# A change to a kernel

A Trainium2 kernel in raw Bass. Each change is traced through the code before it is run; then its result is given, and at the end why.

## The inputs

From the reference program:

~~~python
kernel_name = 'mk_conv_attn_hybrid_d2_conv_nhwc512_r2_369eb1'
~~~

The reference program's inputs, by name, type and shape:

~~~text
x: float32 [8, 32, 32, 256]
L0_conv_w_qkv: float32 [256, 768]
L0_conv_q_gamma: float32 [32]
L0_conv_q_beta: float32 [32]
L0_conv_k_gamma: float32 [32]
L0_conv_k_beta: float32 [32]
L1_attn_w_qkv: float32 [768, 256]
L1_attn_w_agg: float32 [256, 256]
L1_attn_b_agg: float32 [256]
L1_ffn_gate_weight: float32 [1, 256, 8]
L1_ffn_experts: float32 [8, 256, 256]
~~~

## The kernel

This version passes the check below. Parts that the changes do not touch are left out, as marked.

~~~python
import numpy as np
import concourse.bass as bass
from concourse import mybir
from contextlib import ExitStack
from dataclasses import dataclass, field
F32 = mybir.dt.float32
F32R = mybir.dt.float32r
I32 = mybir.dt.int32
U32 = mybir.dt.uint32
ALU = mybir.AluOpType
ACT = mybir.ActivationFunctionType
AX = mybir.AxisListType
P = 128
B = 8
N = 1024
C = 256
T = N // P
CH = C // P
H = 8
DH = C // H
HG = P // DH
G = H // HG
E = 8
M = N // E
GROUP = C // 32
BANK = 512
QB = 256
NQB = N // QB
BLOCK_UNITS = T
UNITS = G * NQB * BLOCK_UNITS
PAIRS = UNITS // 2
BLOCK_PAIRS = BLOCK_UNITS // 2
SINKHORN_ITERS = 8
LN_EPS = 1e-5
CLIP = 1e-6
PICKED = 6
LOOKAHEAD = 4
TILES = 2
PROBS = 4
DIRECT = 2
SHARED = 3
MAX_ROW = 3 * DH
RSQRT_SEED = 0x5F3759DF
SAFE_SCORE = 64.0
GROUPS = ((0, 5), (5, 7), (7, B))
def spread(steps, slots):
    rests = sum(x[1] for x in steps if x[0] == "rest")
    share = sum(WORK[x[0]] for x in steps if x[0] != "rest") / (slots - rests) or 1.0
    done, out = 0.0, [[] for _ in range(slots)]
    for x in steps:
        if x[0] == "rest":
            done += x[1]
        else:
            out[min(int(done + 1e-6), slots - 1)].append(x)
            done += WORK[x[0]] / share
    return out
def order(attend, front, store):
    store_part = {"agg", "store_stats", "store_rows", "z2T", "gate"}
    attend_part = {"resid"}
    steps = [("rest", 0.5), ("xT", 1, 0), ("xT", 0, 1), ("agg", 0), ("agg", 1), ("agg", 2), ("agg", 3),
             ("store_stats", 0), ("xT", 1, 1), ("xT", 0, 0), ("agg", 4), ("agg", 5), ("x_stats",), ("agg", 6),
             ("store_rows", 0), ("rest", 1), ("agg", 7), ("gmean",), ("store_rows", 1), ("store_rows", 2),
             ("gvar",), ("store_stats", 1), ("z2T", 0), ("store_rows", 3), ("z2T", 1), ("z2T", 2), ("z2T", 3),
             ("xn", 0), ("gate", 0), ("rest", 2), ("qk0", 0), ("gate", 1), ("store_rows", 4), ("qk0", 1), ("xn", 1),
             ("gate", 2), ("store_rows", 5), ("z2T", 4), ("rest", 1), ("store_rows", 6), ("qk0", 2), ("gate", 3),
             ("v0", 0), ("z2T", 5), ("z2T", 6), ("store_rows", 7), ("v0", 1), ("gate", 4), ("z2T", 7), ("gate", 5),
             ("resid", 0), ("qk0", 3), ("v0", 2), ("x_sum",), ("gate", 6), ("v0", 3), ("head_stats", 0), ("qk0", 4),
             ("resid", 1), ("v0", 4), ("qk0", 5), ("gate", 7), ("resid", 2), ("v0", 5), ("qk0", 6),
             ("head_scale", 0), ("resid", 3), ("resid", 4), ("v0", 6), ("qk0", 7), ("head_scale", 1), ("rest", 1),
             ("resid", 5), ("v0", 7), ("head_stats", 1), ("sumv",), ("head_scale", 2), ("qT", 1, 0), ("qT", 0, 0),
             ("rest", 1.25), ("resid", 6), ("resid", 7), ("head_scale", 3), ("rest", 1.5), ("qT", 1, 1), ("dots",),
             ("lin", 0), ("qT", 0, 1), ("lin", 1), ("lin", 2), ("lin", 3), ("rest", 1), ("front_stats", 0),
             ("rest", 2.25), ("lin", 4), ("lin", 5), ("lin", 6), ("lin", 7), ("front_stats", 1), ("front_rows", 0),
             ("front_rows", 1), ("front_rows", 2), ("rest", 1), ("front_rows", 3), ("rest", 0.25), ("zT", 1, 0),
             ("zT", 0, 0), ("front_rows", 4), ("proj", 0, 0), ("proj", 1, 0), ("square", 0, 0), ("proj", 2, 0),
             ("norms", 0, 0), ("square", 1, 0), ("front_rows", 5), ("front_rows", 6), ("front_rows", 7),
             ("proj", 3, 0), ("norms", 1, 0), ("square", 2, 0), ("zT", 0, 1), ("zT", 1, 1), ("norms", 2, 0),
             ("square", 3, 0), ("proj", 0, 1), ("proj", 1, 1), ("rest", 0.5), ("norms", 3, 0), ("square", 0, 1),
             ("v", 0), ("norms", 0, 1), ("square", 1, 1), ("v", 1), ("norms", 1, 1), ("proj", 2, 1), ("v", 2),
             ("square", 2, 1), ("proj", 3, 1), ("norms", 2, 1), ("square", 3, 1), ("v", 3), ("norms", 3, 1),
             ("rest", 2)]
    wanted = {"store": store, "attend": attend, "front": front, "rest": attend and front}
    part = {k: "store" for k in store_part} | {k: "attend" for k in attend_part} | {"rest": "rest"}
    return [x for x in steps if wanted[part.get(x[0], "front")]]
def first_order():
    steps = [x for x in order(False, True, False) if x[0] not in ("zT", "proj", "v", "square", "norms")]
    rows = [steps.index(("front_rows", t)) for t in range(T)]
    head, tail = steps[:rows[0]], [("front_rows", t) for t in range(T)]
    head.insert(head.index(("gvar",)) + 1, ("center",))
    at = head.index(("sumv",)) + 1
    head[at:at] = [("weights_T", i) for i in range(2 * CH)] + [("bias",)]
    assert steps[rows[0]:] == tail
    early = [*tail[:4], ("zT", 0, 0), ("zT", 1, 0), tail[4], ("proj", 0, 0), tail[5], ("proj", 1, 0), tail[6], tail[7],
             ("zT", 0, 1), ("zT", 1, 1), ("copy_queries", 0), ("proj", 0, 1), ("proj", 1, 1), ("copy_queries", 1),
             ("v", 0), ("v", 1), ("v", 2), ("v", 3),
             ("proj", 2, 0), ("proj", 3, 0), ("proj", 2, 1), ("proj", 3, 1)]
    squares = [x for j, h in ((2, 0), (3, 0), (2, 1), (3, 1), (0, 0), (1, 0), (0, 1), (1, 1))
               for x in (("square", j, h), ("norms", j, h))]
    return head + early, squares
@dataclass(eq=False)
class Routing:
    groups: tuple
    def __post_init__(self):
        self.duos = [(g, e, tuple(range(b, min(b + TILES, stop)))) for g, (first, stop) in enumerate(self.groups)
                     for e in range(E) for b in range(first, stop, TILES)]
        self.duos_per_expert = [-(-(stop - first) // TILES) for first, stop in self.groups]
    def size(self, g):
        return self.groups[g][1] - self.groups[g][0]
    def scaled(self, g, it):
        return 5 * it + g * (5 * SINKHORN_ITERS + 1)
    def topped(self, g):
        return g * 3 * (M // 8)
    def same_batches_before(self, d):
        g, e, _ = self.duos[d]
        return d - self.duos_per_expert[g] if e else None
    def sinkhorn(self, g, first=0, stop=SINKHORN_ITERS):
        return [(kind, g, it) for it in range(first, stop) for kind in ("sums", "col_scale", "row_sums", "row_scale")]
    def selection(self, g):
        return [("rank", g)] + [("top", g, r, k) for r in range(M // 8) for k in range(3)] + [("lists", g), ("choose", g)]
    def experts(self, *groups):
        mine = [d for d, (g, _, _) in enumerate(self.duos) if g in groups]
        steps = [("pick", d) for d in mine[:LOOKAHEAD]]
        for i, d in enumerate(mine):
            steps.append(("turn", d))
            if i:
                steps += [("expert", d - 1), ("put", d - 1)]
            steps += [("pick", x) for x in mine[i + LOOKAHEAD:i + LOOKAHEAD + 1]]
        return steps + [("expert", mine[-1]), ("put", mine[-1])]
WORK = {"agg": 1.1, "store_stats": 0.5, "store_rows": 0.22, "z2T": 0.4, "gate": 0.4, "xT": 0.6, "x_stats": 0.4,
        "gmean": 0.3, "gvar": 0.21, "xn": 0.8, "x_sum": 0.2, "resid": 0.0, "qk0": 1.8, "v0": 0.9,
        "head_stats": 0.28, "head_scale": 0.8, "sumv": 0.9, "dots": 3.5, "qT": 0.5, "lin": 1.1, "front_stats": 0.5,
        "front_rows": 0.1, "zT": 0.9, "proj": 1.8, "v": 1.8, "square": 0, "copy_queries": 0, "center": 0, "weights_T": 0, "bias": 0, "norms": 0.5, "bound_rows": 0.5,
        "bound": 0.3}
BANKLESS = {"store_stats", "store_rows", "front_stats", "front_rows", "x_stats", "xn", "x_sum", "resid", "head_stats",
            "head_scale", "square", "copy_queries", "center", "bound_rows", "col_scale", "row_sums", "row_scale", "top", "pick", "put"}
def bank_uses(slots, freed_scores):
    uses, times, turn = {}, [0] * (SHARED + 4), 0
    for n, slot in enumerate(slots):
        for s in slot:
            if s[1][0] not in BANKLESS:
                i = turn % (SHARED + 4 if n >= freed_scores else SHARED)
                uses[s] = i, times[i]
                times[i] += 1
                turn += 1
    return uses
def hybrid_kernel(nc, x, w0, q_gamma, q_beta, k_gamma, k_beta, w1, wagg, bagg, wgate, wexp, out):
    tokens = nc.dram_tensor("tokens_scratch", (B * N, 2 * C), F32).ap()
    logits_d = nc.dram_tensor("logits_scratch", (B, P, T * E), F32).ap()
    x_v = x.rearrange("b h w c -> b (h w) c").rearrange("b (t p) c -> b p t c", p=P)
    out_v = out.rearrange("b h w c -> b (h w) c").rearrange("b (t p) c -> b p t c", p=P)
    out_rows = out.rearrange("b h w c -> (b h w) c")
    tok_v = tokens.rearrange("(b t p) c -> b p t c", p=P, t=T)
    with ExitStack() as ctx:
        def sb(name, shape, dt=F32):
            return ctx.enter_context(nc.sbuf_tensor(name, shape, dt))
        ident = sb("ident", [P, P])
        ones = sb("ones", [P, P])
        gn_mean = sb("gn_mean", [P, P])
        head_mask = sb("head_mask", [P, P])
        head_ones = sb("head_ones", [P, P], F32R)
        w0_sb = sb("w0_sb", [P, CH, 3 * C])
        w1T = sb("w1T", [P, CH, 3 * C])
        waggT = sb("waggT", [P, CH, C])
        bias = sb("bias", [P, C])
        gate_w = sb("gate_w", [P, CH, E])
        gb = sb("gb", [P, 4])
        flip = sb("flip", [P, P])
        first_token = sb("first_token", [P, B], I32)
        first_token_f = sb("first_token_f", [P, B])
        x_sb = sb("x_sb", [P, T, C])
        w0_in = ctx.enter_context(nc.semaphore("w0_in"))
        build_setup(nc, locals())
        phase = ExitStack()
        with phase:
            build_attention(nc, phase, locals())
def build_setup(nc, env):
    ident, ones, gn_mean, head_mask = env["ident"], env["ones"], env["gn_mean"], env["head_mask"]
    flip, first_token = env["flip"], env["first_token"]
    with ExitStack() as ctx:
        def sem(name):
            return ctx.enter_context(nc.semaphore(name))
        filled, constants, x_in = sem("filled"), sem("constants"), sem("x_in")
        activated, masks_ready = sem("activated"), sem("masks_ready")
        block = ctx.enter_context(nc.Block())
        @block.sync
        def _(sp):
            sp.dma_start(env["x_sb"][:, :, :], env["x_v"][0, :, :, :]).then_inc(x_in, 16)
            sp.dma_start(env["w0_sb"][:, :, :], env["w0"].rearrange("(c p) n -> p c n", p=P)).then_inc(env["w0_in"], 16)
            sp.wait_ge(x_in, 16)
        @block.gpsimd
        def _(pool):
            pool.memset(ident[:, :], 0.0).then_inc(filled, 1)
            pool.memset(ones[:, :], 1.0).then_inc(filled, 1)
            pool.memset(gn_mean[:, :], 1.0 / GROUP).then_inc(filled, 1)
            pool.memset(head_mask[:, :], 1.0 / N).then_inc(filled, 1)
            pool.memset(flip[:, :], 0.0).then_inc(filled, 1)
            pool.wait_ge(filled, 5)
            pool.affine_select(out=ident[:, :], in_=ident[:, :], compare_op=ALU.not_equal, fill=1.0,
                               base=0, pattern=[[-1, P]], channel_multiplier=1).then_inc(constants, 1)
            for n, (mat, width) in enumerate(((gn_mean, GROUP), (head_mask, DH))):
                blocks = P // width
                view = mat[:, :].rearrange("p (g w) -> p g w", w=width)
                pool.affine_select(out=view, in_=view, compare_op=ALU.is_ge, fill=0.0, base=0,
                                   pattern=[[-width, blocks], [0, width]],
                                   channel_multiplier=1).then_inc(constants, 1)
                pool.wait_ge(constants, 2 + 2 * n)
                pool.affine_select(out=view, in_=view, compare_op=ALU.is_ge, fill=0.0, base=width - 1,
                                   pattern=[[width, blocks], [0, width]],
                                   channel_multiplier=-1).then_inc(constants, 1)
            pool.affine_select(out=flip[:, :], in_=flip[:, :], compare_op=ALU.not_equal, fill=1.0,
                               base=1 - P, pattern=[[1, P]], channel_multiplier=1).then_inc(constants, 1)
            pool.iota(first_token[:, :], pattern=[[N, B]], base=0, channel_multiplier=0).then_inc(constants, 1)
            pool.wait_ge(constants, 7)
        @block.scalar
        def _(act):
            act.wait_ge(filled, 2)
            act.activation(env["gb"][:, 0:1], ones[:, 0:1], ACT.Copy).then_inc(activated, 1)
            act.wait_ge(activated, 1)
        @block.vector
        def _(dve):
            dve.wait_ge(constants, 7)
            dve.tensor_scalar(env["head_ones"][:, :], head_mask[:, :], float(N), None, ALU.mult).then_inc(masks_ready, 1)
            dve.tensor_copy(env["first_token_f"][:, :], first_token[:, :]).then_inc(masks_ready, 1)
            dve.wait_ge(masks_ready, 2)
class Chain:
    def __init__(self, engine, done):
        self.engine, self.done, self.count = engine, done, 0
    def __call__(self, instruction):
        instruction.then_inc(self.done, 1)
        self.count += 1
        self.engine.wait_ge(self.done, self.count)
def rsqrt(pool, link, v, y, half):
    link(pool.tensor_scalar(y.bitcast(I32), v.bitcast(I32), -0.5, float(RSQRT_SEED), ALU.mult, ALU.add))
    for _ in range(3):
        link(pool.tensor_tensor(half, y, y, ALU.mult))
        link(pool.tensor_tensor(half, half, v, ALU.mult))
        link(pool.tensor_scalar(half, half, -0.5, 1.5, ALU.mult, ALU.add))
        link(pool.tensor_tensor(y, y, half, ALU.mult))
def build_attention(nc, ctx, env):
    def sb(name, shape, dt=F32):
        return ctx.enter_context(nc.sbuf_tensor(name, shape, dt))
    key_stack = sb("key_stack", [P, H, N], F32R)
    query_stack = sb("query_stack", [P, H, N], F32R)
    hi = sb("hi", [P, 4, N])
    lo = sb("lo", [P, 4, N])
# ... lines 246 to 272 left out
    qk0 = lo[:, :, :].rearrange("p j n -> p (j n)").rearrange("p (t n) -> p t n", n=2 * C)
    sumv_sb = hi[:, 3, 0:C]
    x_sum, dots_sb = (hi[:, 3, C * i:C * (i + 1)].rearrange("p (c n) -> p c n", c=CH) for i in (1, 2))
    bn6 = sb("bn6", [P, T, 6])
    mv = sb("mv", [P, T, 2])
    bn_x = sb("bn_x", [P, 2 * CH, 6])
    mv_x = sb("mv_x", [P, CH, 2])
    small = sb("small", [P, 8, CH])
    ss = sb("ss", [P, T, 2 * H])
    hr = sb("hr", [P, T, 2 * H])
    hh = sb("hh", [P, T, 2 * H])
    ln_v = sb("ln_v", [P, T])
    ln_r = sb("ln_r", [P, T])
    ln_h = sb("ln_h", [P, T])
    ln_b = sb("ln_b", [P, T])
    max2 = probs[:, 0, 0:2 * HG * T].rearrange("p (n a) -> p n a", a=2)
    max1 = probs[:, 1, 0:HG * T]
    max_rows = probs[0:HG * T, 2, 0:P]
    logits_sb = gates[:, 0, :, :].rearrange("p t e -> p (t e)")
    picked = [m.rearrange("p a n -> p (a n)").rearrange("p (i j n) -> p i j n", i=2, j=TILES)[:, i]
              for m in (chan[:, :, :], x_sb[:, :, :]) for i in range(2)]
    picked += [m.rearrange("p (j n) -> p j n", j=TILES)
               for m in (hi[:, 1, :], v_all[:, G, :, :].rearrange("p t n -> p (t n)"))]
    picked_T = hi[:, 0, :].rearrange("p (i c n) -> p i c n", i=2, c=CH)
    best_f, lists = work[:, 0:M], work[:, M:3 * M]
    from_first, chosen_f = work[:, 3 * M:3 * M + B * E], work[:, 3 * M + B * E:4 * M]
    expert_w = lo[:, :, :].rearrange("p j n -> p (j n)").rearrange("p (e c n) -> p e c n", e=E, c=CH)
    score_ps = [ctx.enter_context(nc.psum_tensor(f"scores{i}", [P, HG * QB], F32)) for i in range(2)]
    acc_ps = ctx.enter_context(nc.psum_tensor("acc", [P, BANK], F32))
    shared_ps = [ctx.enter_context(nc.psum_tensor(f"shared{i}", [P, BANK], F32)) for i in range(SHARED)]
    w1_nat = probs[:, 0:2, :].rearrange("p i n -> p (i n)")[:, 0:6 * C].rearrange("p (o n) -> p o n", n=C)
    wagg_nat = probs[:, 2, 0:CH * C].rearrange("p (o n) -> p o n", n=C)
    bagg_row = probs[0:1, 3, 0:C]
    head_sum = work[:, 0:CH * 2 * H].rearrange("p (c h) -> p c h", c=CH)
    names = ("x_loaded to_turn_in small_in first_keys_in0 first_keys_in1 group_copied0 group_copied1 v_copied1 max_row_in0 max_row_in1 tokens_out z_out0 z_out1 "
             "gates_in expert_w_in scaled topped chosen "
             "logits_out full0 full1 full2 full3 full4 full5 full6 read0 read1 read2 read3 read4 read5 read6 scores_ready exp_done weighed mean_ready dev_ready "
             "channel_r_ready xn_ready x_sum_ready squared squares_summed head_v_ready head_r_ready "
             "head_scaled last_heads_scaled dots_ready z_ready hi_ready moments_ready row_r_ready pool_done "
             "stats_ready x_stats_ready z2_ready maxima_ready resid_ready dve_done one_row_in summed "
             "blocks_done acc_copied norm_squared bound_ready shift_known attn_ready recip_ready").split()
    sems = {n: ctx.enter_context(nc.semaphore(n)) for n in names}
    nums = sorted(s.num for s in sems.values())
    assert nums == list(range(nums[0], nums[-1] + 1))
    first_queries_in = [ctx.enter_context(nc.semaphore(f"first_queries_in{h}")) for h in range(2)]
    picked_in, scattered = ([[ctx.enter_context(nc.semaphore(f"{n}{again}_{i}")) for i in range(PICKED)]
                             for again in range(2)] for n in ("picked_in", "scattered"))
    env = dict(env)
    env.update(locals())
    def ended():
        nc.all_engine_barrier()
        nc.gpsimd.sem_clear(range(nums[0], nums[-1] + 1))
        nc.all_engine_barrier()
    ended()
    routing = Routing(GROUPS)
    segments = [Segment(front=0)] + [Segment(attend=b, front=b + 1 if b + 1 < B else None, store=b - 1 if b else None)
                                     for b in range(B)] + [Segment(store=B - 1, last=True)]
    add_routing(routing, segments)
    build_segments(nc, env, segments, routing, first_x_loaded=True, shifted_by_max=False)
    ended()
    needs_shift = nc.values_load(shifted[0:1, 0:1], min_val=0, max_val=1)
    with nc.If(needs_shift > 0):
        with nc.Fori(0, B) as b:
            build_segments(nc, env, [Segment(front=b)], None, first_x_loaded=False, shifted_by_max=True)
            ended()
            build_shift(nc, env)
            ended()
            build_segments(nc, env, [Segment(attend=b), Segment(store=b)], None, first_x_loaded=False,
                           shifted_by_max=True)
            ended()
        routing = Routing(((0, B),))
        steps = routing.sinkhorn(0) + routing.selection(0) + routing.experts(0)
        build_segments(nc, env, [Segment(chains=[(0, 1, steps)])], routing, first_x_loaded=False, shifted_by_max=True)
        ended()
def copy_half(eng, env, tensor, half, copied):
    hi, lo = env["hi"], env["lo"]
    stack, j, parts = {"query": (env["query_stack"], 0, (hi, hi, lo)), "key": (env["key_stack"], 1, (hi, lo, hi))}[tensor]
    tokens = slice(N // 2 * half, N // 2 * (half + 1))
    for r in range(HG):
        for quarter, part in enumerate(parts):
            eng.dma_start(stack[DH * quarter:DH * (quarter + 1), r, tokens].bitcast(F32),
                          part[DH * r:DH * (r + 1), j, tokens]).then_inc(copied, 16)
def copy_group(sp, env, g):
    hi, lo, query_stack, key_stack, s = (env[k] for k in ("hi", "lo", "query_stack", "key_stack", "sems"))
    for r in range(HG):
        h, src = HG * g + r, slice(DH * r, DH * (r + 1))
        for quarter, q_part, k_part in ((0, hi, hi), (1, hi, lo), (2, lo, hi)):
            dst = slice(DH * quarter, DH * (quarter + 1))
            sp.dma_start(query_stack[dst, h, :].bitcast(F32), q_part[src, 2 * g, :]) \
              .then_inc(s[f"group_copied{g}"], 16)
            sp.dma_start(key_stack[dst, h, :].bitcast(F32), k_part[src, 2 * g + 1, :]) \
              .then_inc(s[f"group_copied{g}"], 16)
STACK_DMAS = 6 * HG * 16
HALF_DMAS = 3 * HG * 16
def build_shift(nc, env):
    s, ident, ones = env["sems"], env["ident"], env["ones"]
    query_stack, key_stack, max2, max1, max_rows, shared_ps = (
        env[k] for k in ("query_stack", "key_stack", "max2", "max1", "max_rows", "shared_ps"))
    TILES = HG * T * 2
    USES = TILES + 1
    def full(eng, k):
        eng.wait_ge(s[f"full{k % 2}"], k // 2 + 1)
        return shared_ps[k % 2]
    with nc.Block() as block:
        @block.sync
        def _(sp):
            copy_group(sp, env, 1)
            sp.dma_start(key_stack[MAX_ROW:MAX_ROW + 1, :, :].bitcast(F32).rearrange("p h (c n) -> p (h c) n", n=P),
                         ones[MAX_ROW:MAX_ROW + 1, :].unsqueeze(1).to_broadcast([1, H * N // P, P])) \
              .then_inc(s["one_row_in"], 16)
            sp.wait_ge(s["one_row_in"], 16)
            for g in range(G):
                k = g * USES + TILES
                sp.wait_ge(s[f"read{k % 2}"], k // 2 + 1)
                sp.dma_start(query_stack[MAX_ROW:MAX_ROW + 1, HG * g:HG * (g + 1), :].bitcast(F32),
                             max_rows[:, :]).then_inc(s[f"max_row_in{g}"], 16)
                sp.wait_ge(s[f"max_row_in{g}"], 16)
        @block.tensor
        def _(pe):
            pe.wait_ge(s["group_copied1"], STACK_DMAS)
            for g in range(G):
                for n in range(USES):
                    k = g * USES + n
                    r, qt, kh = n // (2 * T), n // 2 % T, n % 2
                    if k >= 2:
                        pe.wait_ge(s[f"read{k % 2}"], k // 2)
                    if n < TILES:
                        last = pe.matmul(shared_ps[k % 2][:, :],
                                         query_stack[0:MAX_ROW, HG * g + r, P * qt:P * (qt + 1)],
                                         key_stack[0:MAX_ROW, HG * g + r, BANK * kh:BANK * (kh + 1)],
                                         start=True, stop=True)
                    else:
                        pe.wait_ge(s["maxima_ready"], g + 1)
                        last = pe.transpose(shared_ps[k % 2][0:HG * T, 0:P], max1[:, :], ident[:, :])
                    last.then_inc(s[f"full{k % 2}"], 1)
        @block.vector
        def _(dve):
            for g in range(G):
                for n in range(USES):
                    k = g * USES + n
                    if n < TILES:
                        ps = full(dve, k)
                        dve.tensor_reduce(max2[:, n // 2, n % 2:n % 2 + 1], ps[:, :], AX.X, ALU.max) \
                           .then_inc(s[f"read{k % 2}"], 1)
                        continue
                    for j in (k - 2, k - 1):
                        dve.wait_ge(s[f"read{j % 2}"], j // 2 + 1)
                    dve.tensor_reduce(max1[:, :], max2[:, :, :], AX.X, ALU.max).then_inc(s["maxima_ready"], 1)
        @block.scalar
        def _(act):
            for g in range(G):
                k = g * USES + TILES
                if g:
                    act.wait_ge(s["max_row_in0"], 16)
                ps = full(act, k)
                act.activation(max_rows.bitcast(F32R), ps[0:HG * T, 0:P], ACT.Copy, scale=-1.0) \
                   .then_inc(s[f"read{k % 2}"], 1)
        @block.gpsimd
        def _(pool):
            for g in range(G):
                pool.wait_ge(s[f"max_row_in{g}"], 16)
@dataclass(eq=False)
class Segment:
    front: object = None
    attend: object = None
    store: object = None
    last: bool = False
    fronts: int = 0
    attends: int = 0
    stores: int = 0
    scaled_before: int = 0
    scaled_last_before: int = 0
    pool_quarters: int = 0
    chains: list = field(default_factory=list)
    base_slots: int = 0
    early: list = field(default_factory=list)
    tail_slots: int = 1
    earlier_front: object = None
    projections: list = field(default_factory=list)
    squares: list = field(default_factory=list)
    deferred: list = field(default_factory=list)
    def has(self, part):
        return {"front": self.front, "attend": self.attend, "store": self.store}[part] is not None
    @property
    def groups(self):
        return self.attends + self.has("attend")
@dataclass(eq=False)
class Slot:
    pair: object
    steps: list
    @property
    def halves(self):
        middle = (len(self.steps) + 1) // 2
        return self.steps[:middle], self.steps[middle:]
def spaced(routing, g, first, apart):
    return [(first + apart * it, first + apart * it + 0.5 * apart, routing.sinkhorn(g, it, it + 1))
            for it in range(SINKHORN_ITERS)]
def add_routing(routing, segments):
    plan = {5: spaced(routing, 0, 19.75, 1.5),
            6: [(5.5, 31.0, routing.selection(0))],
            7: [(11.25, 31, routing.experts(0)[:80]), *spaced(routing, 1, 15.25, 1.3),
                (25.0, PAIRS, routing.selection(1)[:34])],
            8: [(0.5, 7.5, routing.experts(0)[80:]), (3.75, 11.5, routing.selection(1)[34:]),
                (11, 28, routing.experts(1)), *spaced(routing, 2, 10, 0.6),
                (15.25, 29.0, routing.selection(2)), (27.5, 40, routing.experts(2))]}
    _, squares = first_order()
    segments[0].deferred = squares
    segments[1].chains = [(0.5, 16, squares, segments[0])]
    for k, chains in plan.items():
        segments[k + 1].chains = chains
    segments[-1].tail_slots = 40
    early = [("agg", 0), ("agg", 1), ("agg", 2), ("agg", 3), ("store_stats", 0), ("store_rows", 0),
             ("store_rows", 1), ("z2T", 0), ("store_rows", 2), ("z2T", 1), ("store_rows", 3), ("z2T", 2),
             ("gate", 0), ("z2T", 3), ("gate", 1), ("gate", 2), ("gate", 3)]
    segments[-1].early = early
    segments[-2].chains.append((25.50, 32.00, early, segments[-1]))
    segments[-2].base_slots, segments[-1].base_slots = 15, 9
def merged(seg, slots):
    placed = [(k + i / len(slot), 0, (seg, x)) for k, slot in enumerate(slots) for i, x in enumerate(slot)]
    for n, (first, stop, steps, *of) in enumerate(seg.chains):
        placed += [(first + (stop - first) * i / len(steps), n + 1, (of[0] if of else seg, x))
                   for i, x in enumerate(steps)]
    out = [[] for _ in slots]
    for at, _, x in sorted(placed, key=lambda p: p[:2]):
        out[int(at)].append(x)
    return out
def lay_out(segments, shifted_by_max):
    fronts = attends = stores = scaled = scaled_last = 0
    earlier_front = None
    plan = []
    for seg in segments:
        seg.fronts, seg.attends, seg.stores = fronts, attends, stores
        seg.scaled_before, seg.scaled_last_before = scaled, scaled_last
        seg.earlier_front = earlier_front
        seg.pool_quarters = 3 if seg.has("attend") else 2
        steps = order(seg.has("attend"), seg.has("front"), seg.has("store"))
        if seg.deferred:
            steps = sum(first_order(), [])
        steps = [x for x in steps if x not in seg.early]
        if shifted_by_max:
            steps = [x for x in steps if x[0] not in ("square", "norms")]
        elif seg.last:
            steps = [("bound_rows",), *steps, ("bound",)]
        seg.projections, seg.squares = ([x[1:] for x in steps if x[0] == kind] for kind in ("proj", "square"))
        steps = [x for x in steps if x not in seg.deferred]
        dealt = (PAIRS if seg.has("front") else PAIRS // 2) if seg.has("attend") else 1
        dealt = seg.base_slots or dealt
        dealt = spread(steps, dealt) + [[]] * ((PAIRS if seg.has("attend") else seg.tail_slots) - dealt)
        for k, slot in enumerate(merged(seg, dealt)):
            plan.append(Slot(PAIRS * attends + k if seg.has("attend") else None, slot))
        if seg.has("front"):
            fronts += 1
            scaled += seg.pool_quarters
            scaled_last += 4 - seg.pool_quarters
            earlier_front = seg
        attends += seg.has("attend")
        stores += seg.has("store")
    return plan
def build_segments(nc, env, segments, routing, first_x_loaded, shifted_by_max):
    s = env["sems"]
    plan = lay_out(segments, shifted_by_max)
    stack = slice(0, MAX_ROW + shifted_by_max)
    pairs = sum(slot.pair is not None for slot in plan)
    units = 2 * pairs
    freed_scores = len(plan) - segments[-1].tail_slots if segments[-1].last else len(plan)
    use = bank_uses([slot.steps for slot in plan], freed_scores)
    (key_stack, query_stack, hi, lo, v_all, x_sb, chan, rows, lin_out, resid, attn_T, probs, squares,
     qT, z2T, qk0, dots_sb, sumv_sb, x_sum, bn6, bn_x, mv, mv_x, small, ss, hr, hh, ln_v, ln_r, ln_h, ln_b,
     prob_sum, acc_sb, head_ones, norm_sq, norm_max, pair_max, bound, shifted, logits_sb, score_ps, acc_ps,
     shared_ps) = (env[k] for k in (
        "key_stack query_stack hi lo v_all x_sb chan rows lin_out resid attn_T probs squares "
        "qT z2T qk0 dots_sb sumv_sb x_sum bn6 bn_x mv mv_x small ss hr hh ln_v ln_r ln_h ln_b "
        "prob_sum acc_sb head_ones norm_sq norm_max pair_max bound shifted logits_sb score_ps acc_ps "
        "shared_ps").split())
    ident, ones, gn_mean, head_mask, w0_sb, w1T, waggT, bias, gate_w, gb = (env[k] for k in (
        "ident ones gn_mean head_mask w0_sb w1T waggT bias gate_w gb").split())
    (gates, col, col_r, row, row_r, slot_token, slot_gate, work, picked, picked_T, best, best_f, best_i, lists,
     from_first, chosen_f, expert_w, flip, first_token_f, tokens, out_rows) = (env[k] for k in (
        "gates col col_r row row_r slot_token slot_gate work picked picked_T best best_f best_i lists from_first "
        "chosen_f expert_w flip first_token_f tokens out_rows").split())
    x_preloaded = int(first_x_loaded)
    all_fronts = sum(seg.has("front") for seg in segments)
    all_attends = sum(seg.has("attend") for seg in segments)
    all_stores = sum(seg.has("store") for seg in segments)
    added = T - 1 - DIRECT
    first_front = next((seg for seg in segments if seg.deferred), None)
    first_queries_in = env["first_queries_in"]
    last_front = next((seg for seg in reversed(segments) if seg.has("front")), None)
    store_of = {seg.store: seg for seg in segments if seg.has("store") and not shifted_by_max}
    home = {x: seg for slot in plan for seg, x in slot.steps if routing}
    def await_copied(eng, fronts):
        if first_front and fronts:
            for h in range(2):
                eng.wait_ge(s[f"first_keys_in{h}"], HALF_DMAS)
                eng.wait_ge(first_queries_in[h], HALF_DMAS)
            fronts -= 1
        await_count(eng, "group_copied0", STACK_DMAS * fronts)
    def direct(blk):
        return bool(segments[-1].last) and blk // (G * NQB) == all_attends - 1
    def projected(seg, j, h):
        return 8 * seg.fronts + seg.projections.index((j, h)) + 1
    def bank(seg, step):
        i, nth = use[seg, step]
        n = i - SHARED
        return shared_ps[i] if n < 0 else score_ps[n // 2][:, BANK * (n % 2):BANK * (n % 2 + 1)], i, nth
    def await_full(eng, seg, *step):
        ps, i, nth = bank(seg, step)
        eng.wait_ge(s[f"full{i}"], nth + 1)
        return ps
    def read(instruction, seg, *step):
        instruction.then_inc(s[f"read{bank(seg, step)[1]}"], 1)
    def await_read(eng, seg, *step):
        _, i, nth = bank(seg, step)
        eng.wait_ge(s[f"read{i}"], nth + 1)
    def await_count(eng, name, count):
        if count:
            eng.wait_ge(s[name], count)
    picked_in, scattered = (env[k][shifted_by_max] for k in ("picked_in", "scattered"))
    def group_gates(g):
        return gates[:, routing.groups[g][0]:routing.groups[g][1]]
    def gates_by_tile(g):
        return work[:, 0:T * E * routing.size(g)].rearrange("p (t k b e) -> p t k b e", t=T // 2, k=2, e=E)
    def picked_before(d):
        return 16 * sum(len(routing.duos[n][2]) for n in range((d - 1) % PICKED, d, PICKED))
    def await_scattered(eng, d):
        eng.wait_ge(scattered[d % PICKED], picked_before(d + 1))
    def await_tiles_free(eng):
        if last_front:
            for t in range(T - 2, T):
                await_read(eng, last_front, "lin", t)
            for k in range(T // 2 - 2, T // 2):
                await_read(eng, last_front, "v", k)
    def await_small(eng):
        if first_front:
            eng.wait_ge(s["small_in"], 16 * (1 + 4 * HG))
    def await_hi_free(eng):
        await_copied(eng, all_fronts)
    def scale_heads(eng, seg, quarter):
        for t in range(T // 4 * quarter, T // 4 * (quarter + 1)):
            await_read(eng, seg, "qk0", t)
            view = qk0[:, t, :].rearrange("p (h d) -> p h d", d=DH)
            last = eng.tensor_tensor(view, view, hr[:, t, :].unsqueeze(2).to_broadcast([P, 2 * H, DH]), ALU.mult)
        return last
    with nc.Block() as block:
        @block.sync
        def _(sp):
            if first_front:
                sp.dma_start(env["w1_nat"], env["w1"].rearrange("(c p) n -> p c n", p=P)).then_inc(s["to_turn_in"], 16)
                sp.dma_start(env["wagg_nat"], env["wagg"].rearrange("(c p) n -> p c n", p=P)) \
                  .then_inc(s["to_turn_in"], 16)
                sp.dma_start(env["bagg_row"], env["bagg"].rearrange("(a n) -> a n", a=1)).then_inc(s["to_turn_in"], 16)
                sp.dma_start(gate_w[:, :, :], env["wgate"][0, :, :].rearrange("(c p) n -> p c n", p=P)) \
                  .then_inc(s["small_in"], 16)
                for col, v in enumerate(("q_gamma", "q_beta", "k_gamma", "k_beta")):
                    for r in range(HG):
                        sp.dma_start(gb[DH * r:DH * (r + 1), col:col + 1],
                                     env[v].rearrange("(n a) -> n a", a=1)).then_inc(s["small_in"], 16)
            if routing and not all_attends:
                sp.dma_start(gates[:, :, :, :].rearrange("p b t e -> p b (t e)"),
                             env["logits_d"].rearrange("b p n -> p b n")).then_inc(s["gates_in"], 16)
            if not first_x_loaded and all_fronts:
                sp.dma_start(x_sb[:, :, :], env["x_v"][segments[0].front, :, :, :]).then_inc(s["x_loaded"], 16)
            for n, seg in enumerate(segments):
                if seg.has("attend"):
                    await_count(sp, "weighed", UNITS * seg.attends)
                    if seg.earlier_front:
                        for h in range(2):
                            for j in range(2, 4):
                                await_read(sp, seg.earlier_front, "proj", j, h)
                    copy_group(sp, env, 1)
                    if seg.earlier_front:
                        for k in range(T // 2 - 2, T // 2):
                            await_read(sp, seg.earlier_front, "v", k)
                    sp.dma_start(v_all[:, G - 1, :, :], v_all[:, G, :, :]).then_inc(s["v_copied1"], 16)
                if routing and not seg.has("front") and (seg.has("attend") or not all_attends):
                    await_count(sp, "group_copied1", STACK_DMAS * all_attends)
                    sp.dma_start(expert_w, env["wexp"].rearrange("e (c p) o -> p e c o", p=P)) \
                      .then_inc(s["expert_w_in"], 16)
                if seg.has("store"):
                    for h in range(2):
                        part = slice(T // 2 * h, T // 2 * (h + 1))
                        await_read(sp, seg, "agg", part.stop - 2)
                        await_read(sp, seg, "agg", part.stop - 1)
                        sp.dma_start(env["out_v"][seg.store, :, part, :], resid[:, part, :]) \
                          .then_inc(s["tokens_out"], 16)
                        sp.dma_start(env["tok_v"][seg.store, :, part, 0:C], resid[:, part, :]) \
                          .then_inc(s["tokens_out"], 16)
                    for h in range(2):
                        part = slice(T // 2 * h, T // 2 * (h + 1))
                        sp.wait_ge(s["z2_ready"], T * seg.stores + part.stop)
                        sp.dma_start(env["tok_v"][seg.store, :, part, C:2 * C], rows[:, part, :]) \
                          .then_inc(s[f"z_out{h}"], 16)
                    if shifted_by_max:
                        for t in range(T - 2, T):
                            await_read(sp, seg, "gate", t)
                        sp.dma_start(env["logits_d"][seg.store, :, :], logits_sb[:, :]).then_inc(s["logits_out"], 16)
                if seg.has("front"):
                    if n + 1 < len(segments) and segments[n + 1].has("front"):
                        for t in range(T - 2, T):
                            await_read(sp, seg, "lin", t)
                        sp.dma_start(x_sb[:, :, :], env["x_v"][segments[n + 1].front, :, :, :]) \
                          .then_inc(s["x_loaded"], 16)
                    if seg.has("attend"):
                        sp.wait_ge(s["weighed"], UNITS * seg.attends + UNITS // 2)
                    for h in range(2):
# ... lines 678 to 695 left out
            def front_of(a):
                return next((seg for seg in segments if seg.has("front")
                             and seg.fronts == a - 1 + segments[0].has("front")), None)
# ... lines 699 to 739 left out
            def total(blk):
                pe.wait_ge(s["summed"], 2 * added * (blk + 1))
                for r in range(HG):
                    last = pe.matmul(acc_ps[DH * r:DH * (r + 1), QB:2 * QB], ones[:, 0:DH],
                                     prob_sum[:, QB * r:QB * (r + 1)], start=False, stop=True,
                                     skip_group_check=True, tile_position=(0, DH * r))
                last.then_inc(s["blocks_done"], 1)
            def transposes(ps, *blocks):
                for j, m in enumerate(blocks):
                    last = pe.transpose(ps[:, P * j:P * (j + 1)], m, ident[:, :])
                return last
            def product(out, pairs):
                for j, (stationary, moving) in enumerate(pairs):
                    last = pe.matmul(out, stationary, moving, start=j == 0, stop=j == len(pairs) - 1)
                return last
# ... lines 755 to 912 left out
            def layer_norm(src, t, moments):
                act.wait_ge(s["row_r_ready"], moments + t // (T // 2) + 1)
                return act.activation(rows[:, t, :], src[:, t, :], ACT.Identity,
                                      bias=ln_b[:, t:t + 1], scale=ln_r[:, t:t + 1])
# ... lines 917 to 993 left out
            def copy_acc(blk):
                act.wait_ge(s["blocks_done"], blk + 1)
                await_count(act, "attn_ready", blk)
                act.activation(acc_sb[:, :], acc_ps[:, :], ACT.Copy) \
                   .then_inc(s["acc_copied"], 1)
            def exponential(u):
                act.wait_ge(s["scores_ready"], u + 1)
                if u >= PROBS:
                    v = u - PROBS
                    act.wait_ge(s["weighed"], v + 1)
                    act.wait_ge(s["summed"], 2 * (added * (v // T) + min(max(v % T, 1), added)))
                act.activation(probs[:, u % PROBS, :], score_ps[u % 2][:, :], ACT.Exp, scale=DH ** -0.5) \
                   .then_inc(s["exp_done"], 1)
# ... lines 1007 to 1025 left out
            def divide(blk):
                a, g, qb = blk // (G * NQB), blk % (G * NQB) // NQB, blk % NQB
                if direct(blk):
                    return
                pool.wait_ge(s["recip_ready"], blk + 1)
                if a and blk % (G * NQB) == 0:
                    storing = next(seg for seg in segments if seg.has("store") and seg.stores == a - 1)
                    for t in range(T - 2, T):
                        await_read(pool, storing, "agg", t)
                pool.tensor_tensor(attn_T[:, g, QB * qb:QB * (qb + 1)], acc_sb[:, 0:QB],
                                   acc_sb[:, QB:2 * QB], ALU.mult).then_inc(s["attn_ready"], 1)
            def negative_product(out, a, b):
                link(pool.tensor_tensor(out, a, b, ALU.mult))
                link(pool.tensor_scalar(out, out, -1.0, None, ALU.mult))
            def row_deviations(h, n):
                part = slice(T // 2 * h, T // 2 * (h + 1))
                pool.wait_ge(s["moments_ready"], n + 1)
                link(pool.tensor_scalar(ln_v[:, part], mv[:, part, 1], LN_EPS, None, ALU.add))
                rsqrt(pool, link, ln_v[:, part], ln_r[:, part], ln_h[:, part])
                negative_product(ln_b[:, part], mv[:, part, 0], ln_r[:, part])
                pool.sem_inc(s["row_r_ready"], 1)
# ... lines 1047 to 1125 left out
            def statistics(src, t):
                dve.bn_stats(bn6[:, t, :], src[:, t, :]).then_inc(s["stats_ready"], 1)
            def add_tokens(seg, st, target, source):
                kind, t = st
                ps = await_full(dve, seg, *st)
                read(dve.tensor_tensor(target[:, t, :], ps[:, 0:C], source[:, t, :], ALU.add), seg, *st)
                if t % (T // 2):
                    await_read(dve, seg, kind, t - 1)
                    statistics(target, t - 1)
            def moments(seg, kind, src, h, n):
                part = range(T // 2 * h, T // 2 * (h + 1))
                await_read(dve, seg, kind, part.stop - 1)
                statistics(src, part.stop - 1)
                dve.wait_ge(s["stats_ready"], T // 2 * (n + 1))
                for t in part:
                    last = dve.bn_aggr(mv[:, t, :], bn6[:, t, :])
                last.then_inc(s["moments_ready"], 1)
            def row_deviations(h, n):
                part = slice(T // 2 * h, T // 2 * (h + 1))
                v, y, half = ln_v[:, part], ln_r[:, part], ln_h[:, part]
                dve.wait_ge(s["moments_ready"], n + 1)
                link(dve.tensor_scalar(v, mv[:, part, 1], LN_EPS, None, ALU.add))
                link(dve.tensor_scalar(y.bitcast(I32), v.bitcast(I32), -0.5, float(RSQRT_SEED), ALU.mult, ALU.add))
                for _ in range(3):
                    link(dve.tensor_tensor(half, y, y, ALU.mult))
                    link(dve.scalar_tensor_tensor(out=half, in0=half, scalar=-0.5, in1=v, op0=ALU.mult, op1=ALU.mult))
                    link(dve.scalar_tensor_tensor(out=y, in0=half, scalar=1.5, in1=y, op0=ALU.add, op1=ALU.mult))
                dve.scalar_tensor_tensor(out=ln_b[:, part], in0=mv[:, part, 0], scalar=-1.0, in1=y, op0=ALU.mult,
                                         op1=ALU.mult).then_inc(s["row_r_ready"], 1)
# ... lines 1155 to 1368 left out
            def of(g, m):
                return m[:, routing.groups[g][0]:routing.groups[g][1]]
# ... lines 1371 to 1412 left out
_INS = ['x', 'L0_conv_w_qkv', 'L0_conv_q_gamma', 'L0_conv_q_beta', 'L0_conv_k_gamma', 'L0_conv_k_beta',
        'L1_attn_w_qkv', 'L1_attn_w_agg', 'L1_attn_b_agg', 'L1_ffn_gate_weight', 'L1_ffn_experts']
_OUTS = [((8, 32, 32, 256), 'float32')]
def kernel(**inputs):
# ... lines 1417 to 1422 left out
    for name in _INS:
        a = _np.ascontiguousarray(inputs[name])
        arrays[f"in_{name}_dram"] = a
        args.append(nc.dram_tensor(f"in_{name}_dram", a.shape, _mybir.dt.from_np(a.dtype), kind="ExternalInput").ap())
    for i, (shape, dtype) in enumerate(_OUTS):
        dt = _mybir.dt.from_np(_np.dtype(dtype))
        args.append(nc.dram_tensor(f"out_{i}_dram", shape, dt, kind="ExternalOutput").ap())
# ... lines 1430 to 1433 left out
~~~

## The check

Each version is built for the chip and then run in the instruction-level simulator with its race detector on. The run must end, and the outputs must be finite and agree with the reference within bounds. A version can fail by a data race, a semaphore race, a deadlock, NaN or inf, wrong values, a read of memory that it has not written, or a refusal by the build. The simulator fills memory that was never written with NaN and refuses most reads of bytes that still belong to an earlier tile.

## Change 1, to the kernel above

~~~diff
--- before.py
+++ after.py
@@ -42,7 +42,7 @@
 MAX_ROW = 3 * DH
 RSQRT_SEED = 0x5F3759DF
 SAFE_SCORE = 64.0
-GROUPS = ((0, 5), (5, 7), (7, B))
+GROUPS = ((0, 5), (5, B))
 def spread(steps, slots):
     rests = sum(x[1] for x in steps if x[0] == "rest")
     share = sum(WORK[x[0]] for x in steps if x[0] != "rest") / (slots - rests) or 1.0
@@ -470,11 +470,9 @@
 def add_routing(routing, segments):
     plan = {5: spaced(routing, 0, 19.75, 1.5),
             6: [(5.5, 31.0, routing.selection(0))],
-            7: [(11.25, 31, routing.experts(0)[:80]), *spaced(routing, 1, 15.25, 1.3),
-                (25.0, PAIRS, routing.selection(1)[:34])],
-            8: [(0.5, 7.5, routing.experts(0)[80:]), (3.75, 11.5, routing.selection(1)[34:]),
-                (11, 28, routing.experts(1)), *spaced(routing, 2, 10, 0.6),
-                (15.25, 29.0, routing.selection(2)), (27.5, 40, routing.experts(2))]}
+            7: [(11.25, 31, routing.experts(0)[:80])],
+            8: [(0.5, 20.0, routing.experts(0)[80:]), *spaced(routing, 1, 10, 0.6),
+                (15.25, 29.0, routing.selection(1)), (28.5, 40, routing.experts(1))]}
     _, squares = first_order()
     segments[0].deferred = squares
     segments[1].chains = [(0.5, 16, squares, segments[0])]
~~~

### Trace

1. The diff, hunk by hunk.
 - `GROUPS` changes from three groups to `((0, 5), (5, B))`. This alters `Routing.groups`, `duos`, `duos_per_expert`, every `groups[g]` slice of `gates`, and the counts `scaled(g, it)` and `topped(g)`.
 - `plan[7]` loses `spaced(routing, 1, 15.25, 1.3)` and `selection(1)[:34]`. `segments[8]` keeps `experts(0)[:80]`.
 - `plan[8]`, on `segments[9]`, gets `experts(0)[80:]` over 0.5 to 20, sinkhorn 1 from 10, selection 1 over 15.25 to 29, and experts 1 over 28.5 to 40. No buffer or semaphore is declared anew.

2. Is every step still dealt exactly once? Group 0 has 3 duos for each of 8 experts: d = 0..23. Group 1 now gives (5,6) and (7,) per expert: d = 24..39. The old total was 24+8+8 = 40, the same. `experts(0)` has 24×4 = 96 steps, so `[:80]` and `[80:]` cover it; `[80:]` opens with put 18, pick 23, turn 20. Selection 1 has 1+48+2 = 51 steps, now unsplit. Nothing names group 2.

3. Does a chain run outside its slots? `merged` uses `out[int(at)]`, and `tail_slots = 40`. Experts 1 has 64 steps with spacing 11.5/64 = 0.18, the last at 39.82, in slot 39. Sinkhorn 1 runs from 10 to about 14.7. Both fit.

4. Are the logits of batches 5, 6 and 7 made before sinkhorn 1? `segments[6]` stores batch 4, `segments[8]` batch 6, and `segments[9]` batch 7. The early gates 0..3 of batch 7 sit in `segments[8]` at 25.5 to 32. The rest is dealt over `base_slots` 9, so gate 7 is in slot 8 at the latest. Sinkhorn 1 starts in slot 10. The old group 2 began at the same place with the same batch 7, so this bound is unmoved.

5. Can the picks come ahead of the selection and block it? Choose(1), i = 50, is at 15.25+13.75×50/51 = 28.73; lists(1) is at 28.46. Picks 24 and 25 are at 28.5 and 28.68, ahead of choose; pick 26 is at 28.86, and turn 24 at 29.22. In the old layout `experts(2)` had 32 steps from 27.5, spaced 0.39: four picks at 27.5, 27.89, 28.28 and 28.67, all ahead of choose(2) at 28.73, three ahead of lists(2). The new order is a milder case of one already executed, and no turn precedes choose.

6. Do the counts survive a group of three? `scaled(1, 0)` is 41 and `topped(1)` is 48, following from all of group 0 being done first. Group 0's sinkhorn is in `segments[6]` and its selection in `segments[7]`, both before `segments[9]`. `picked_before(d)` sums real duo lengths at stride 6, so the mixture 2,1,2,1 is counted. `same_batches_before` gives d-2 for group 1; d = 26 is (5,6) with e = 1 and points to 24, also (5,6). d = 27 points to 25, both (7,). The wait names an earlier put, so it forms no cycle.

7. Is there room? `gates_by_tile(1)` needs 64×3 = 192 columns of `work`, against 320 for group 0. The k b e axis is 2×3×8 = 48 wide, against 80 for group 0 and 128 for the fallback's `((0, B),)`. The slice `gates[:, 5:8]` lies inside B = 8.

8. Does group 0's expert tail overlap with group 1's routing harmfully? Experts 0 ends before 20; lists(1) and choose(1) come after 28.4, and groups use distinct batch slices by `of(g, m)`. Earlier, experts 1 overlapped sinkhorn 2 and selection 2 in the same manner. Picks 24..27 reuse picked slots 0..3 of duos 18..21, whose puts precede slot 20. Sinkhorn 1 no longer overlaps an unfinished selection, removing one sharing of `work`.

9. Do bank turns break? `bank_uses` recounts from the new slots, and `bank` hands the same pair to `await_full` and `await_read`. The freed-score boundary is `len(plan) - 40`, unmoved. The removed chain carried its own steps' waits only.

10. Could values change by grouping? The fallback routes all eight batches as one group, so the grouping does not define the result. The bodies of the rank, top, lists and choose steps are left out; a fixed assumption about sizes there cannot be ruled out.

11. No fault follows from the printed lines. The riskiest access is the early picks of duos 24 and 25 ahead of choose(1), which the earlier, harsher order of step 5 closes. The forecast is that the version passes.

Verdict before the run: it passes the check (chance of passing: 86 in 100).

### Result

The version passed the check. It also gave the right result on a Trainium2 chip.

## Why change 1 passed

A near version deadlocked:

~~~text
DeadlockException: Deadlock detected!
simulate(): machine quiescent with 14 timeline(s) still parked — deadlock:
  Core 0: PE waits for PL, PL waits for DVE, DVE waits for PE.
  The program has branches, so an instruction said to be still to come may never run.
  Core 0: PE is stuck at I-10422 (Matmult, kernel.py:879): picked_in0_0 (Sem176) is 128 and must be >= 160. PL I-16939 (DMACopy, kernel.py:1097) would add 16, but comes 3 instructions after I-16935, where PL is stuck; 5 more instructions would add to it.
[cut]
~~~

From that version to this one:

~~~diff
--- before.py
+++ after.py
@@ -473,5 +473,5 @@
             7: [(11.25, 31, routing.experts(0)[:80])],
             8: [(0.5, 20.0, routing.experts(0)[80:]), *spaced(routing, 1, 10, 0.6),
-                (15.25, 29.0, routing.selection(1)), (27.5, 40, routing.experts(1))]}
+                (15.25, 29.0, routing.selection(1)), (28.5, 40, routing.experts(1))]}
     _, squares = first_order()
     segments[0].deferred = squares
~~~

The weak place is the start of `experts(1)` beside the end of `selection(1)`. `merged` places steps by time, and that becomes the order in which each engine meets them. A `turn` runs on PE after its pick, and the picks wait on Pool for the selection.

Here (28.5, 40, `experts(1)`) spaces 64 steps by 0.18, so turn 24, the fifth, falls at 29.22. `choose` is the last of 51 steps in (15.25, 29.0) and falls at 28.73. Every turn follows it.

With 27.5 the spacing is 0.195: turn 24 falls at 28.28 and turn 25 at 28.67, ahead of `choose`; turn 24 even precedes `lists` at 28.46. PE then stops in turn 24 before the selection's remaining PE work.

The message fits. `picked_in0_0` at 128 is the 8 tiles of duos 0, 6, 12 and 18, and 160 adds the two tiles of duo 24. PL waits for DVE and DVE for PE. Which selection step DVE is in is likely `lists` or `choose`; their bodies are not printed.

The earlier kernel also began its last experts at 27.5, but with 32 steps, so its first turn fell at 29.06. The rule comes from the code and the message: an in-order engine must not meet a wait before work of its own which that wait depends on.

The trace in hindsight. The forecast was right. Step 5 decided it: turn 24 at 29.22 against choose(1) at 28.73, so "no turn precedes choose". The near run bears this out.

Step 1 is false in listing `scaled(g, it)` and `topped(g)` among what `GROUPS` alters: both are formulas in `g` and fixed constants, which no group size enters.

Step 3 is false in "from 10 to about 14.7": the last sinkhorn chain spans 14.2 to 14.5, its last step at 14.425. Step 8 is false in "Sinkhorn 1 no longer overlaps an unfinished selection": before the change it was sinkhorn 2, from 10, that overlapped `selection(1)[34:]`, which ran to 11.5; sinkhorn 1 ended before 25.0 and overlapped none.

Steps 6, 8 and 10 rest partly on left-out bodies. The pass settles step 10's doubt about fixed sizes for this grouping.

To carry over. When a chain's time range or step count changes, recompute where its first blocking step falls against the last step of the chain that feeds it, on the same in-order engine.
